# A change to a kernel

A Trainium2 kernel in raw Bass. Each change is traced through the code before it is run; then its result is given, and at the end why.

## The inputs

From the reference program:

~~~python
kernel_name = 'mk_decoder_preln_d2_seqx_r4_e7abf7'
~~~

The reference program's inputs, by name, type and shape:

~~~text
x: float32 [4, 512, 512]
ctx_1024: float32 [4, 512, 256]
L0_attn_in_proj_w: float32 [2048, 512]
L0_attn_conv_w: float32 [1024, 4]
L0_attn_conv_b: float32 [1024]
L0_attn_x_proj_w: float32 [160, 1024]
L0_attn_dt_ln_w: float32 [128]
L0_attn_B_ln_w: float32 [16]
L0_attn_C_ln_w: float32 [16]
L0_attn_dt_proj_w: float32 [1024, 128]
L0_attn_dt_bias: float32 [1024]
L0_attn_A_log: float32 [1024, 16]
L0_attn_D_skip: float32 [1024]
L0_attn_out_proj_w: float32 [512, 1024]
L0_xattn_Wq: float32 [512, 2048]
L0_xattn_Wk: float32 [256, 2048]
L0_xattn_Wv: float32 [256, 2048]
L0_xattn_Wo: float32 [2048, 512]
L0_xattn_gq: float32 [128]
L0_xattn_gk: float32 [128]
L0_ffn_gate_w: float32 [8, 512]
L0_ffn_W: float32 [512, 512]
L0_ffn_atoms: float32 [64, 4096]
L0_ffn_expert_atom_weights: float32 [8, 64]
L0_ffn_importance: float32 [8, 4096]
L0_ffn_mask_idx: int32 [4096]
L1_attn_Wq: float32 [512, 512]
L1_attn_Wk: float32 [512, 512]
L1_attn_Wv: float32 [512, 512]
L1_attn_Wo: float32 [512, 512]
L1_xattn_Wq: float32 [512, 512]
L1_xattn_bq: float32 [512]
L1_xattn_Wk: float32 [256, 512]
L1_xattn_bk: float32 [512]
L1_xattn_Wv: float32 [256, 512]
L1_xattn_bv: float32 [512]
L1_xattn_Wkv_dca: float32 [256, 1024]
L1_xattn_bkv_dca: float32 [1024]
L1_xattn_qn_w: float32 [32]
L1_xattn_qn_b: float32 [32]
L1_xattn_kn_w: float32 [32]
L1_xattn_kn_b: float32 [32]
L1_xattn_kn_dca_w: float32 [32]
L1_xattn_kn_dca_b: float32 [32]
L1_xattn_Wo: float32 [512, 512]
L1_xattn_bo: float32 [512]
L1_ffn_gate_w: float32 [12, 512]
L1_ffn_w1: float32 [12, 64, 512]
L1_ffn_w2: float32 [12, 512, 64]
L1_ffn_w3: float32 [12, 64, 512]
~~~

## The kernel

This version passes the check below. Parts that the changes do not touch are left out, as marked.

~~~python
import math
from contextlib import ExitStack, contextmanager
import numpy as np
import concourse.bass as bass
from concourse import mybir
F32 = mybir.dt.float32
BF16 = mybir.dt.bfloat16
I32 = mybir.dt.int32
U32 = mybir.dt.uint32
ALU = mybir.AluOpType
ACT = mybir.ActivationFunctionType
AX_X = mybir.AxisListType.X
ABSMAX = bass.bass_isa.ReduceOp.absmax
ds = bass.ds
P = 128
NB = 4
S = 512
H = 512
T = NB * S
TT = S // P
HC = H // P
FIRST_SEM = 200
MAGIC = 12582912.0
@contextmanager
def section(nc, *names):
    with ExitStack() as ctx:
        sems = [ctx.enter_context(nc.semaphore(n, num=FIRST_SEM + k)) for k, n in enumerate(names)]
        with nc.Block() as block:
            yield (block, *sems)
        nc.all_engine_barrier(sems_to_clear=range(FIRST_SEM, FIRST_SEM + len(names)))
class Order:
    def __init__(self, eng, sem):
        self.eng, self.sem, self.n = eng, sem, 0
    def after(self, ins):
        ins.then_inc(self.sem, 1)
        self.n += 1
        self.eng.wait_ge(self.sem, self.n)
def flat(ap):
    return ap.rearrange("p a n -> p (a n)")
def spread(ap, n):
    return ap.unsqueeze(1).broadcast_to([ap.shape[0], n, ap.shape[1]])
def along(ap, n):
    return ap.unsqueeze(2).broadcast_to([ap.shape[0], ap.shape[1], n])
def rsqrt(dve, own, r, v, t):
    own.after(dve.tensor_scalar(t.bitcast(I32), v.bitcast(I32), 1, None, ALU.logical_shift_right))
    own.after(dve.tensor_scalar(r.bitcast(I32), t.bitcast(I32), -1.0, float(0x5F3759DF), ALU.mult, ALU.add))
    for _ in range(4):
        own.after(dve.tensor_tensor(t, r, r, ALU.mult))
        own.after(dve.scalar_tensor_tensor(out=t, in0=t, scalar=-0.5, in1=v, op0=ALU.mult, op1=ALU.mult))
        own.after(dve.scalar_tensor_tensor(out=r, in0=t, scalar=1.5, in1=r, op0=ALU.add, op1=ALU.mult))
def constants(nc, ident, identb):
    with section(nc, "const_pool", "const_dve") as (block, s_pool, s_dve):
        @block.gpsimd
        def _(pool):
            pool.memset(ident[:], 0.0).then_inc(s_pool, 1)
            pool.wait_ge(s_pool, 1)
            pool.affine_select(out=ident[:], in_=ident[:], compare_op=ALU.not_equal, fill=1.0, base=0,
                               pattern=[[-1, P]], channel_multiplier=1).then_inc(s_pool, 1)
        @block.vector
# ... lines 60 to 82 stand in the diff
                return xT[:, :, t * P:(t + 1) * P], ps[:, t % R, :].rearrange("p (c t) -> p c t", c=HC)
            @block.vector
            def _(dve):
# ... lines 86 to 92 stand in the diff
                    lo, hi = g * NT // GR, (g + 1) * NT // GR
                    for t in range(lo, hi):
                        ins = dve.bn_stats(st[:, t, :], xa[:, t, :])
                    own.after(ins)
                    for t in range(lo, hi):
                        ins = dve.bn_aggr(mv[:, t, :], st[:, t, :])
                    own.after(ins)
                    own.after(dve.tensor_scalar(rs[:, 0, lo:hi], mv[:, lo:hi, 1], 1e-5, None, ALU.add))
                    rsqrt(dve, own, rs[:, 2, lo:hi], rs[:, 0, lo:hi], rs[:, 1, lo:hi])
                    if quant is not None:
                        own.after(dve.tensor_scalar(rs[:, 2, :], rs[:, 2, :], 1.0 / quant, None, ALU.mult))
                    dve.scalar_tensor_tensor(out=rs[:, 0, lo:hi], in0=mv[:, lo:hi, 0], scalar=-1.0, in1=rs[:, 2, lo:hi],
                                             op0=ALU.mult, op1=ALU.mult).then_inc(s_rs, 1)
                for t in range(NT + 2):
                    if t < NT and quant is not None:
                        rounded(t)
                    if t >= 2 and t - 2 not in by_act:
                        dve.wait_ge(s_tr, t - 1)
                        dve.tensor_copy(*out(t - 2)).then_inc(s_ed, 1)
            @block.scalar
            def _(act):
# ... lines 114 to 138 stand in the diff
S_IN, S_Z, S_U, S_DTLN, S_B, S_C, S_DT, S_Y = 0.05, 0.02, 0.01, 0.02, 0.02, 0.02, 0.01, 0.01
QCH = 2048
PAD = 4
W_IN, W_CONV, W_X, W_DT, W_OUT = range(5)
NG = 2
NCH = NS // NG
TPT = CT
def mamba(nc, A, x_dram, xa, u, gate, owq, dtq, zero, rmw, ident, identb):
    with ExitStack() as ctx:
        def sb(name, shape, dt, c=ctx):
            return c.enter_context(nc.sbuf_tensor(name, shape, dt))
# ... lines 150 to 155 left out
        mx = sb("mx", [P, 8], F32)
# ... lines 157 to 161 left out
        bct = sb("bct", [2 * NS, T], BF16)
        with ExitStack() as c2:
            xwq = sb("xwq", [P, CT, XP], BF16, c2)
            lnw = sb("lnw", [P, XP], F32, c2)
            wq = sb("wq", [P, HC, 2 * DIN], BF16, c2)
            mamba_weights(nc, A, u, gate, dtq, wq, owq, dwq, xwq, cw, cb, dtb, dsk, a_neg, lnw, mx, mxa, winv, wsc, kk, sel)
            hs = sb("hs", [P, CT, NB, PAD + S], BF16, c2)
            with ExitStack() as c3:
                xq = sb("xq", [P, HC, T], BF16, c3)
                table = rmw[0]
                rows = CELLS // 4
# ... lines 173 to 180 left out
def mamba_weights(nc, A, u, gate, dtq, wq, owq, dwq, xwq, cw, cb, dtb, dsk, a_neg, lnw, mx, mxa, winv, wsc, kk, sel):
    raw_in, raw_x, raw_dt, raw_out = raw_weights(u, gate, owq, dtq)
    near = gate[:].rearrange("p c t -> p (c t)").bitcast(F32)[:, 2 * QCH:4 * QCH].rearrange("p (k n) -> p k n", k=2)
    with ExitStack() as ctx:
# ... lines 185 to 188 left out
        with section(nc, "w_ld", "w_ln", "w_mx", "w_mxa", "w_exp", "w_own", "w_pool", "w_inv", "w_near", "w_int",
# ... lines 190 to 192 left out
            def _(sp):
                sp.dma_start(cw[:], A["conv_w"]).then_inc(s_ld, 16)
                sp.dma_start(cb[:], A["conv_b"]).then_inc(s_ld, 16)
                sp.dma_start(dtb[:], A["dt_bias"]).then_inc(s_ld, 16)
                sp.dma_start(dsk[:], A["D_skip"]).then_inc(s_ld, 16)
                sp.dma_start(alog[:], A["A_log"]).then_inc(s_ld, 16)
                sp.wait_ge(s_ld, 80)
            @block.scalar
            def _(act):
                act.dma_start(lnw[:], A["ln_ws"].partition_broadcast(P)).then_inc(s_ln, 16)
                act.wait_ge(s_ln, 16)
                act.wait_ge(s_ld, 80)
                act.activation(a_neg[:], alog[:], ACT.Exp).then_inc(s_exp, 1)
                act.wait_ge(s_inv, 1)
                for i, (w, lo, hi) in enumerate(chunks):
# ... lines 208 to 210 left out
                    act.activation(n, raws[w][:, lo:hi], ACT.Copy, scale=winv[:, w:w + 1], bias=MAGIC).then_inc(s_near, 1)
                    act.wait_ge(s_near, i + 1)
                    act.activation(n, n, ACT.Copy, bias=-MAGIC).then_inc(s_int, 1)
            @block.gpsimd
            def _(pool):
                pool.memset(sel[:], 0.0).then_inc(s_pool, 1)
                pool.wait_ge(s_pool, 1)
                pool.affine_select(out=sel[:], in_=sel[:], compare_op=ALU.not_equal, fill=1.0, base=0,
                                   pattern=[[-1, 2 * NS], [0, P]], channel_multiplier=1)
                pool.wait_ge(s_mx, 1)
                pool.partition_all_reduce(mxa[:], mx[:], P, ABSMAX).then_inc(s_mxa, 1)
            @block.vector
            def _(dve):
                own = Order(dve, s_own)
                own.after(dve.memset(mx[:], 1.0))
                for w in (W_IN, W_X, W_DT, W_OUT, W_CONV):
                    if w == W_CONV:
                        dve.wait_ge(s_ld, 80)
# ... lines 229 to 232 left out
                dve.reciprocal(winv[:], wsc[:]).then_inc(s_inv, 1)
# ... lines 234 to 244 left out
                for i, (w, lo, hi) in enumerate(chunks):
# ... lines 246 to 252 left out
                    dve.tensor_scalar(outs[w][:, lo:hi], n, MAGIC, MAGIC, ALU.add, ALU.subtract).then_inc(s_done, 1)
                dve.wait_ge(s_done, len(chunks))
                dve.tensor_scalar(dsk[:], dsk[:], S_U, None, ALU.mult)
                dve.wait_ge(s_exp, 1)
# ... lines 257 to 263 left out
CPT = 4
def in_proj_conv(nc, xa, xq, wq, hs, u, gate, cw, cb, kk, identb):
# ... lines 266 to 269 left out
    with ExitStack() as ctx:
        ps = ctx.enter_context(nc.psum_tensor("ip_ps", [P, 2, NB * S], F32))
# ... lines 272 to 275 left out
            def _(pool):
                pool.memset(hs[:, :, :, 0:PAD], 0.0)
        with nc.Fori(0, CT // CPT) as turn:
            with section(nc, "ip_mm", "ip_round", "ip_done", "cv_diag_s", "ip_own") as (
# ... lines 280 to 301 left out
                def _(act):
                    for k, (what, i) in enumerate(steps):
# ... lines 304 to 306 left out
                        if what == "conv":
                            ins = act.activation(t[:, k % 2, :], ps[:, k % 2, :], ACT.Silu,
                                                 scale=kk[:, W_CONV:W_CONV + 1], bias=cb[:, ds(turn * CPT + i, 1)])
                        else:
                            ins = act.activation(t[:, k % 2, :], ps[:, k % 2, :], ACT.Copy, scale=kk[:, W_IN:W_IN + 1],
                                                 bias=MAGIC)
# ... lines 313 to 335 left out
def x_proj(nc, u, xwq, bct, dtq, lnw, kk, identb):
    with ExitStack() as ctx:
        def sb(name, shape, dt):
            return ctx.enter_context(nc.sbuf_tensor(name, shape, dt))
        ps = ctx.enter_context(nc.psum_tensor("xp_ps", [P, TT, 512], F32))
# ... lines 341 to 419 left out
def scan(nc, xa, rmw, u, gate, bct, dtq, dwq, dtb, dsk, a_neg, sel, kk, ident):
    with ExitStack() as ctx:
        def sb(name, shape, dt):
            return ctx.enter_context(nc.sbuf_tensor(name, shape, dt))
# ... lines 424 to 434 left out
            def _(dve):
                dve.memset(lift[:, 0:1], 128.0 - MAGIC)
                dve.memset(lift[:, 1:2], 255.0)
                dve.tensor_scalar(dsk[:], dsk[:], 1.0 / (S_U * S_B * S_C), None, ALU.mult)
# ... lines 439 to 447 left out
def scan_prologue(nc, b, ctx, u, gate, bct, dtq, dwq, dtb, sel, kk, bc, v, e, dt, w):
    bp = ctx.enter_context(nc.psum_tensor("bc_ps", [P, 4, S], F32))
    dps = ctx.enter_context(nc.psum_tensor("dt_ps", [P, 4, S], F32))
    with section(nc, "bc_mm", "bc_cp", "dt_mm", "dt_rnd", "dt_t", "dt_v", "dt_av", "dt_e", "dt_ln", "dt_l", "dt_lp",
# ... lines 452 to 454 left out
        def _(pe):
            for j in range(CT):
                if j >= 4:
                    pe.wait_ge(s_rnd, j - 3)
                pe.matmul(dps[:, j % 4, :], dwq[:, j * P:(j + 1) * P], dtq[:, ds(b * S, S)], start=True,
                          stop=True).then_inc(s_dmm, 1)
            for m in range(2 * NS):
                if m >= 4:
                    pe.wait_ge(s_cp, m - 3)
                pe.matmul(bp[:, m % 4, :], sel[:, m, :], bct[:, ds(b * S, S)], start=True, stop=True).then_inc(s_mm, 1)
        @block.scalar
        def _(act):
            for j in range(CT):
                act.wait_ge(s_dmm, j + 1)
                act.activation(v[:, j, :], dps[:, j % 4, :], ACT.Copy, scale=kk[:, W_DT:W_DT + 1],
                               bias=MAGIC).then_inc(s_rnd, 1)
# ... lines 471 to 487 left out
        def _(pool):
            for j in range(CT):
                pool.wait_ge(s_l, j + 1)
                pool.wait_ge(s_ln, j + 1)
                pool.tensor_tensor(dt[:, j, :], dt[:, j, :], w[:, j % 2, :], ALU.add).then_inc(s_lp, 1)
# ... lines 493 to 521 left out
    step = (b * (CT // TPT) + jj) * TPT
# ... lines 523 to 529 left out
        def _(sp):
            for k in range(TPT):
                sp.wait_ge(s_scatter, (step + k + 1) * 16)
                sp.sem_inc(s_go, 1)
# ... lines 534 to 652 left out
        ps = ctx.enter_context(nc.psum_tensor("op_ps", [P, 8, H], F32))
        with section(nc, "op_mm", "op_out", *(f"op_x{b}" for b in range(NB))) as (block, s_mm, s_out, *s_x):
            @block.sync
            def _(sp):
                for b in range(NB):
                    sp.dma_start(xa[:, b * TT:(b + 1) * TT, :], x_dram[:, b * TT:(b + 1) * TT, :]).then_inc(s_x[b], 16)
                for b in range(NB):
                    sp.wait_ge(s_x[b], 16)
            @block.tensor
            def _(pe):
                for t in range(NB * TT):
                    if t >= 8:
                        pe.wait_ge(s_out, t - 7)
                    for c in range(CT):
                        ins = pe.matmul(ps[:, t % 8, :], yq[:, c, t * P:(t + 1) * P], owq[:, c, :],
                                        start=(c == 0), stop=(c == CT - 1))
                    ins.then_inc(s_mm, 1)
            @block.vector
            def _(dve):
                for t in range(NB * TT):
                    if t % TT == 0:
                        dve.wait_ge(s_x[t // TT], 16)
                    dve.wait_ge(s_mm, t + 1)
                    dve.scalar_tensor_tensor(out=xa[:, t, :], in0=ps[:, t % 8, :], scalar=kk[:, W_OUT:W_OUT + 1],
                                             in1=xa[:, t, :], op0=ALU.mult, op1=ALU.add).then_inc(s_out, 1)
# ... lines 678 to 681 left out
def cross0(nc, A, xa, ident):
    with ExitStack() as ctx:
        def sb(name, shape, dt=F32):
            return ctx.enter_context(nc.sbuf_tensor(name, shape, dt))
        xT = sb("c0_xT", [P, HC, T])
        cT = sb("c0_cT", [P, KC, T])
        wq = sb("c0_wq", [P, 2, HC, XD])
        wkv = sb("c0_wkv", [P, 2, KC, 2 * XD])
        wo = sb("c0_wo", [P, 2, H])
# ... lines 691 to 699 left out
        pr = sb("c0_p", [P, TT, S])
        pT = sb("c0_pT", [P, TT, S])
        oT = sb("c0_oT", [P, S])
        sm = sb("c0_sm", [P, 12, TT])
        rk, rqr, ssk, rq, mx, bias, l, rl = (sm[:, i, :] for i in (4, 5, 6, 7, 8, 9, 10, 11))
# ... lines 705 to 708 left out
        ps = ctx.enter_context(nc.psum_tensor("c0_ps", [P, 8, S], F32))
# ... lines 710 to 712 left out
            def _(dve):
                dve.memset(ones[:], 1.0)
                dve.tensor_tensor(gqk[:], g2[:, 0:1], g2[:, 1:2], ALU.mult)
        with nc.Fori(0, XH // TURN) as turn:
            with section(nc, "c0_w1", "c0_w0", "c0_q", "c0_kv", "c0_kT", "c0_ssq", "c0_S", "c0_PT", "c0_O", "c0_y",
# ... lines 718 to 733 left out
                def _(pe):
# ... lines 735 to 756 left out
                    def keys(n):
                        pe.wait_ge(s_ks, n + 1)
                        for j in range(TT):
                            ins = pe.transpose(ps[:, 0, j * P:(j + 1) * P], ks[:, j, :], ident[:])
                        ins.then_inc(s_kT, 1)
# ... lines 762 to 798 left out
                def _(act):
# ... lines 800 to 808 left out
                    def keys(n):
                        act.wait_ge(s_kT, n + 1)
                        act.activation(kT[:], ps[:, 0, :], ACT.Copy).then_inc(s_kTe, 1)
                    project(0)
                    keys(0)
                    for n in range(STEPS):
                        act.wait_ge(s_bias, n + 1)
                        for j in range(TT):
                            ins = act.activation(pr[:, j, :], ps[:, 4 + j, :], ACT.Exp, scale=rq[:, j:j + 1],
                                                 bias=bias[:, j:j + 1], accum_out=l[:, j:j + 1])
# ... lines 819 to 829 left out
                def _(dve):
# ... lines 831 to 843 left out
                    for n in range(STEPS):
# ... lines 845 to 855 left out
                        for j in range(TT):
# ... lines 857 to 859 left out
                            xt = xa[:, b * TT + j, :]
# ... lines 861 to 863 left out
ST = NSP // P
CELLS = H * H
def sparse_table(nc, A, locu, tot, ident, loads):
    with ExitStack() as ctx:
        def sb(name, shape, dt=F32):
            return ctx.enter_context(nc.sbuf_tensor(name, shape, dt))
# ... lines 870 to 875 left out
        wt = sb("sp_wt", [P, ST, NE0])
# ... lines 877 to 889 left out
        with section(nc, "sp_ld", "sp_ldw", "sp_mx", "sp_e", "sp_awn", "sp_tr", "sp_awT", "sp_del", "sp_sig",
# ... lines 891 to 904 left out
            def _(pool):
                pool.iota(spare[:], pattern=[[0, 1]], base=CELLS, channel_multiplier=1,
                          allow_small_or_imprecise_dtypes=True).then_inc(s_sp, 1)
                pool.wait_ge(s_eq, 1)
                pool.affine_select(out=low[:], in_=eq[:], compare_op=ALU.is_gt, fill=0.0, base=0,
                                   pattern=[[0, ST], [-1, P]], channel_multiplier=1).then_inc(s_low, 1)
            @block.scalar
            def _(act):
                act.wait_ge(s_ld, 80)
                act.activation(imp[:], imp[:], ACT.Sigmoid).then_inc(s_sig, 1)
                act.wait_ge(s_mx, 1)
                act.activation(ae[:], aw[:], ACT.Exp, bias=am[:, 1:2], accum_out=am[:, 2:3]).then_inc(s_e, 1)
# ... lines 917 to 930 left out
            def _(dve):
                own = Order(dve, s_own)
                dve.wait_ge(s_ld, 80)
# ... lines 934 to 945 left out
                dve.wait_ge(s_tr, 1)
# ... lines 947 to 951 left out
                dve.wait_ge(s_low, 1)
# ... lines 953 to 961 left out
def experts0(nc, A, table, xa, ident):
    with ExitStack() as ctx:
        def sb(name, shape, dt=F32):
            return ctx.enter_context(nc.sbuf_tensor(name, shape, dt))
        NTT = NB * TT
        xT = sb("e0_xT", [P, HC, T])
        wT = sb("e0_wT", [P, HC, H])
        gw = sb("e0_gw", [P, HC, NE0])
# ... lines 970 to 982 left out
        ps = ctx.enter_context(nc.psum_tensor("e0_ps", [P, 8, H], F32))
        with section(nc, "e0_lgm", "e0_it", "e0_df", "e0_e2", "e0_y", "e0_own") as (
                block, s_lgm, s_it, s_df, s_e2, s_y, s_own):
            @block.gpsimd
            def _(pool):
                pool.iota(it[:], pattern=[[0, NTT], [1, NE0]], base=0, channel_multiplier=0,
                          allow_small_or_imprecise_dtypes=True).then_inc(s_it, 1)
# ... lines 990 to 1004 left out
            def _(act):
                act.wait_ge(s_df, 1)
                act.activation(rw[:, 1, :], rw[:, 0, :], ACT.Exp).then_inc(s_e2, 1)
            @block.vector
            def _(dve):
# ... lines 1010 to 1031 left out
                dve.tensor_tensor(G[:], oh[:, 0], oh[:, 1], ALU.add).then_inc(s_y, NTT)
                for j in range(NTT):
                    dve.wait_ge(s_lgm, j + 2)
                    dve.tensor_tensor(xa[:, j, :], ps[:, j % 7, :], xa[:, j, :], ALU.add).then_inc(s_y, 1)
        with nc.Fori(0, NE0 // 2) as eh:
            with section(nc, "e0_de", "e0_mm", "e0_out") as (block, s_de, s_mm, s_out):
                @block.scalar
                def _(act):
                    for k in range(2):
                        for c in range(HC):
                            src = d[:, c, :].rearrange("p (r e) -> p r e", e=NE0)[:, :, ds(eh * 2 + k, 1)].rearrange("p r a -> p (r a)")
                            act.activation(de[:, k, c, :], src, ACT.Copy).then_inc(s_de, 1)
                @block.tensor
                def _(pe):
                    for k in range(2):
                        for j in range(NTT):
# ... lines 1048 to 1050 left out
                            for c in range(HC):
                                if j == 0:
                                    pe.wait_ge(s_de, k * HC + c + 1)
                                ins = pe.matmul(ps[:, n % 8, :], xT[:, c, j * P:(j + 1) * P], de[:, k, c, :],
# ... lines 1055 to 1057 left out
                def _(dve):
                    for k in range(2):
                        for j in range(NTT):
                            n = k * NTT + j
                            dve.wait_ge(s_mm, n + 1)
                            if n >= NTT:
                                dve.wait_ge(s_out, n - NTT + 1)
                            dve.scalar_tensor_tensor(out=xa[:, j, :], in0=ps[:, n % 8, :],
                                                     scalar=G[:, j, ds(eh * 2 + k, 1)], in1=xa[:, j, :],
                                                     op0=ALU.mult, op1=ALU.add).then_inc(s_out, 1)
HEAD1 = 16
def attn1(nc, A, xa, ident):
# ... lines 1070 to 1177 stand in the diff
LAST = MAIN - (TT - 1) * P
def cross1(nc, A, xa, ident):
    with ExitStack() as ctx:
        def sb(name, shape, dt=F32, c=ctx):
            return c.enter_context(nc.sbuf_tensor(name, shape, dt))
        wo = sb("c1_wo", [P, HC, H])
        xT = sb("c1_xT", [P, HC, T])
        kT = sb("c1_kT", [P, NB, HC, S])
        v = sb("c1_v", [P, NB, TT, H])
        with ExitStack() as c2:
            wq = sb("c1_wq", [P, HC, H], c=c2)
            wkv = sb("c1_wkv", [P, 4, KC, H], c=c2)
            bq = sb("c1_bq", [P, H], c=c2)
            bo = sb("c1_bo", [P, H], c=c2)
            bk = sb("c1_bk", [P, 2, H], c=c2)
            bv = sb("c1_bv", [P, 2, H], c=c2)
            aff = sb("c1_aff", [P, 6], c=c2)
            cT = sb("c1_cT", [P, KC, T], c=c2)
            cl = sb("c1_cl", [P, NB, 2, KC, P], c=c2)
            loads = [(cT[:], A["ctxT"].rearrange("(c p) t -> p c t", p=P)),
                     (wq[:], A["c1_wq"].rearrange("(c p) n -> p c n", p=P)),
                     (wo[:], A["c1_wo"].rearrange("(c p) n -> p c n", p=P)),
# ... lines 1200 to 1209 left out
def qkv1(nc, wq, wkv, bq, bo, bk, bv, aff, xT, cT, cl, kT, v, xa, ident, ctx):
    ps = ctx.enter_context(nc.psum_tensor("q1_ps", [P, 8, S], F32))
# ... lines 1212 to 1219 left out
    with section(nc, "q1_wk", "q1_wq", "q1_cl", "q1_mm", "q1_ev", "q1_sq", "q1_nrm", "q1_T", "q1_te", "q1_own") as (
# ... lines 1221 to 1262 left out
        def _(act):
            def squares(what, b):
                i = TURNS.index((what, b))
                act.wait_ge(s_ev, (UNITS.index((what, b)) + 1) * TT)
# ... lines 1267 to 1269 left out
            def turned(what, b):
                i = TURNS.index((what, b))
                for g in range(HC):
                    act.wait_ge(s_T, i * HC + g + 1)
                    src = ps[:, 4 + g, :]
                    if what == "q":
                        act.activation(xT[:, g, b * S:(b + 1) * S], src, ACT.Identity, scale=aff[:, 0:1],
                                       bias=aff[:, 1:2]).then_inc(s_te, 1)
                    else:
                        act.activation(kT[:, b, g, 0:MAIN], src[:, 0:MAIN], ACT.Identity, scale=aff[:, 2:3],
                                       bias=aff[:, 3:4])
                        act.activation(kT[:, b, g, MAIN:S], src[:, MAIN:S], ACT.Identity, scale=aff[:, 4:5],
                                       bias=aff[:, 5:6]).then_inc(s_te, 1)
# ... lines 1283 to 1290 left out
        def _(pool):
            pool.memset(cl[:, :, 0, :, LAST:P], 0.0)
            pool.memset(cl[:, :, 1, :, 0:LAST], 0.0)
            for b in range(NB):
                end = (b + 1) * S
                pool.tensor_copy(cl[:, b, 0, :, 0:LAST], cT[:, :, end - P:end - DCA])
                ins = pool.tensor_copy(cl[:, b, 1, :, LAST:P], cT[:, :, end - DCA:end])
            ins.then_inc(s_cl, 1)
            for t in range(NB * TT):
                pool.tensor_tensor(xa[:, t, :], xa[:, t, :], bo[:], ALU.add)
        @block.vector
        def _(dve):
            own = Order(dve, s_own)
            def centre(w, n, sig=None):
# ... lines 1305 to 1310 left out
                else:
                    ins.then_inc(sig, 1)
                    dve.wait_ge(sig, 1)
            def taken(what, b):
                n = UNITS.index((what, b))
                if what != "v" and b:
                    dve.wait_ge(s_T, (TURNS.index((what, b)) - 1) * HC)
                for j in range(TT):
                    dve.wait_ge(s_mm, n * TT + j + 1)
                    if what == "q":
                        dst, bias = raws[1][:, j, :], bq[:]
                    elif what == "k":
                        dst, bias = raws[0][:, j, :], bk[:, j // (TT - 1), :]
                    else:
                        dst, bias = v[:, b, j, :], bv[:, j // (TT - 1), :]
                    dve.tensor_tensor(dst, ps[:, j, :], bias, ALU.add).then_inc(s_ev, 1)
# ... lines 1327 to 1346 left out
def heads1(nc, qT, kT, v, wo, xa, ident, ctx):
    RING = 4
    ps = ctx.enter_context(nc.psum_tensor("h1_ps", [P, 8, S], F32))
    pr = ctx.enter_context(nc.sbuf_tensor("h1_p", [P, RING, 2, S], F32))
    pT = ctx.enter_context(nc.sbuf_tensor("h1_pT", [P, 2, 2, TT, P], F32))
    oT = ctx.enter_context(nc.sbuf_tensor("h1_oT", [P, 2, HC, S], F32))
    dc = ctx.enter_context(nc.sbuf_tensor("h1_dc", [P, RING, 2, DCA], F32))
    sm = ctx.enter_context(nc.sbuf_tensor("h1_sm", [P, RING, 4, 2, 2], F32))
    scale = HD ** -0.5
# ... lines 1356 to 1370 left out
    with section(nc, "h1_S", "h1_bias", "h1_exp", "h1_rl", "h1_pd", "h1_T", "h1_ea", "h1_O", "h1_Oe", "h1_Y", "h1_ye",
                 "h1_own") as (block, s_S, s_bias, s_exp, s_rl, s_pd, s_T, s_ea, s_O, s_Oe, s_Y, s_ye, s_own):
        @block.tensor
        def _(pe):
            def scores(s):
                b, g, j, heads = place(s)
                if s >= 2:
                    pe.wait_ge(s_exp, s - 1)
                for i, h in enumerate(heads):
                    rows = slice(h * HD, (h + 1) * HD)
                    ins = pe.matmul(ps[:, 2 * (s % 2) + i, :], qT[rows, g, b * S + j * P:b * S + (j + 1) * P],
                                    kT[rows, b, g, :], start=True, stop=True)
                ins.then_inc(s_S, 1)
# ... lines 1384 to 1392 left out
            def values(s):
# ... lines 1394 to 1426 left out
        def _(act):
# ... lines 1428 to 1431 left out
            for s in range(N + 3):
                if s < N:
# ... lines 1434 to 1437 left out
                    for i in range(2):
                        act.activation(pr[:, q, i, 0:MAIN], ps[:, 2 * (s % 2) + i, 0:MAIN], ACT.Exp, scale=scale,
                                       bias=sm[:, q, 1, 0, i:i + 1], accum_out=sm[:, q, 2, 0, i:i + 1])
# ... lines 1441 to 1451 left out
        def _(dve):
            own = Order(dve, s_own)
            def added(b, j, bank):
                dve.wait_ge(s_Y, b * TT + j + 1)
                xt = xa[:, b * TT + j, :]
                dve.tensor_tensor(xt, ps[:, bank, :], xt, ALU.add).then_inc(s_ye, 1)
# ... lines 1458 to 1484 left out
NTT = NB * TT
def experts1(nc, A, xa, out, ident):
    with ExitStack() as ctx:
        def sb(name, shape, dt=F32, c=ctx):
            return c.enter_context(nc.sbuf_tensor(name, shape, dt))
        xT = sb("e1_xT", [P, HC, T])
        gw = sb("e1_gw", [P, HC, NE1])
# ... lines 1492 to 1501 left out
        ps = ctx.enter_context(nc.psum_tensor("e1_ps", [P, 8, S], F32))
# ... lines 1503 to 1506 left out
        with nc.Fori(0, NB) as g:
            with section(nc, "f1_a", "f1_b", "f1_w", "f1_bs", "f1_ab", "f1_h", "f1_hw", "f1_y", "f1_ye", "f1_out") as (
                    block, s_a, s_b, s_w, s_bs, s_ab, s_h, s_hw, s_y, s_ye, s_out):
                @block.sync
                def _(sp):
                    for j in range(TT):
                        sp.wait_ge(s_ye, j + 1)
                        sp.dma_start(out[:, ds(g * TT + j, 1), :], xa[:, ds(g * TT + j, 1), :]).then_inc(s_out, 16)
                    sp.wait_ge(s_out, 16 * TT)
# ... lines 1516 to 1536 left out
                def _(act):
                    for f in range(FT):
                        act.wait_ge(s_b, f + 1)
                        act.activation(bs[:, f % 2, :], ps[:, 2 + f % 2, :], ACT.Copy).then_inc(s_bs, 1)
                        act.wait_ge(s_ab, f + 1)
                        act.activation(hh[:, f % 2, :], ab[:, f % 2, :], ACT.Silu).then_inc(s_h, 1)
                @block.vector
                def _(dve):
# ... lines 1545 to 1551 left out
                    for j in range(TT):
                        dve.wait_ge(s_y, j + 1)
                        xt = flat(xa[:, ds(g * TT + j, 1), :])
                        dve.tensor_tensor(xt, ps[:, 6 + j % 2, :], xt, ALU.add).then_inc(s_ye, 1)
def route1(nc, gw, WT, sel, xT, ident, ctx):
    def sb(name, shape, dt=F32):
        return ctx.enter_context(nc.sbuf_tensor(name, shape, dt))
    lg = sb("r1_lg", [P, NTT, NE1])
    ex = sb("r1_ex", [P, NTT, NE1])
    sm = sb("r1_sm", [P, 6, NTT])
# ... lines 1562 to 1571 left out
    ps = ctx.enter_context(nc.psum_tensor("r1_ps", [P, 7, S], F32))
    n_all = SLOTS * NTT * NE1
    with section(nc, "r1_lg", "r1_cen", "r1_ex", "r1_it", "r1_tri", "r1_M", "r1_cum", "r1_W", "r1_tr",
# ... lines 1575 to 1593 left out
        def _(pe):
# ... lines 1595 to 1606 left out
            ins.then_inc(s_tr, 1)
        @block.scalar
        def _(act):
            act.wait_ge(s_cen, 1)
            act.activation(ex[:], lg[:], ACT.Exp).then_inc(s_ex, 1)
            act.wait_ge(s_tr, 1)
            act.activation(WT[:].rearrange("e (a t) -> e a t", t=S), ps[0:NE1, 3:7, :], ACT.Copy)
        @block.vector
        def _(dve):
# ... lines 1616 to 1619 left out
            dve.tensor_tensor(lg[:], lg[:], along(sm[:, 0, :], NE1), ALU.subtract).then_inc(s_cen, 1)
# ... lines 1621 to 1655 left out
            dve.tensor_tensor(W[:], M[:, 0:NTT, :], M[:, NTT:2 * NTT, :], ALU.add).then_inc(s_W, 1)
def program(nc, A, out):
    x_dram = A["x"].rearrange("b (j p) c -> p (b j) c", p=P)
    table = nc.dram_tensor("sparse_table", (CELLS + P, NE0), F32, kind="Internal").ap()
    with ExitStack() as ctx:
        ident = ctx.enter_context(nc.sbuf_tensor("ident", [P, P], F32))
# ... lines 1662 to 1672 left out
        xa = ctx.enter_context(nc.sbuf_tensor("xa", [P, NB * TT, H], F32))
        with ExitStack() as c2:
            u = c2.enter_context(nc.sbuf_tensor("u", [P, CT, T], BF16))
            gate = c2.enter_context(nc.sbuf_tensor("gate", [P, CT, T], BF16))
# ... lines 1677 to 1688 left out
                def _(pool):
                    pool.memset(zero[:], 0.0)
# ... lines 1691 to 1696 left out
def _laid_out(inputs):
# ... lines 1698 to 1700 left out
    for n in ("in_proj_w", "x_proj_w", "dt_proj_w", "out_proj_w"):
        d[n + "T"] = c(i["L0_attn_" + n].T)
    for n in ("conv_b", "dt_bias", "D_skip"):
        d[n] = c(i["L0_attn_" + n].reshape(CT, P).T)
# ... lines 1705 to 1708 left out
    d["gqk"] = np.stack([i["L0_xattn_gq"], i["L0_xattn_gk"]], axis=1)
    d["ctxT"] = c(i["ctx_1024"].reshape(T, CC).T)
    d["c0_wq"] = c(i["L0_xattn_Wq"].reshape(HC, P, XH, XD).transpose(2, 1, 0, 3)[again])
    kv = np.stack([i["L0_xattn_Wk"].reshape(KC, P, XH, XD), i["L0_xattn_Wv"].reshape(KC, P, XH, XD)], axis=3)
    d["c0_wkv"] = c(kv.transpose(2, 1, 0, 3, 4).reshape(XH, P, KC, 2 * XD)[again])
    d["c0_wo"] = c(i["L0_xattn_Wo"].reshape(XH, XD, H)[again])
    d["eaw"] = i["L0_ffn_expert_atom_weights"]
    d["atoms"] = i["L0_ffn_atoms"]
    d["importanceT"] = c(i["L0_ffn_importance"].T)
    d["mask_idx"] = i["L0_ffn_mask_idx"]
# ... lines 1719 to 1726 stand in the diff
    k, v = apart(np.concatenate([i["L1_xattn_Wk"], i["L1_xattn_Wv"]], axis=-1))
    kd, vd = i["L1_xattn_Wkv_dca"][:, :H], i["L1_xattn_Wkv_dca"][:, H:]
    d["c1_wkv"] = c(np.stack([k, v, kd, vd]).reshape(4, KC, P, H).transpose(2, 0, 1, 3))
    d["c1_bk"], d["c1_bv"] = (c(x) for x in apart(np.concatenate([i["L1_xattn_bk"], i["L1_xattn_bv"]])))
    d["c1_bkd"], d["c1_bvd"] = c(i["L1_xattn_bkv_dca"][:H]), c(i["L1_xattn_bkv_dca"][H:])
    for n, m in (("wq", "Wq"), ("wo", "Wo"), ("bq", "bq"), ("bo", "bo")):
        d["c1_" + n] = i["L1_xattn_" + m]
    d["c1_aff"] = c(np.stack([np.tile(i["L1_xattn_" + n], HG) for n in ("qn_w", "qn_b", "kn_w", "kn_b", "kn_dca_w",
                                                                        "kn_dca_b")], axis=1))
    d["e1_gwT"] = c(i["L1_ffn_gate_w"].T)
    d["e1_w1T"] = c(i["L1_ffn_w1"].reshape(NE1 * FE, H).T)
    d["e1_w3T"] = c(i["L1_ffn_w3"].reshape(NE1 * FE, H).T)
    d["e1_w2T"] = c(i["L1_ffn_w2"].transpose(0, 2, 1).reshape(NE1 * FE, H))
    return d
def kernel(**inputs):
# ... lines 1742 to 1744 left out
    arrays, A = {}, {}
    for name, a in _laid_out(inputs).items():
        arrays[f"in_{name}_dram"] = a
        A[name] = nc.dram_tensor(f"in_{name}_dram", a.shape, mybir.dt.from_np(a.dtype), kind="ExternalInput").ap()
    out = nc.dram_tensor("out_0_dram", (NB, S, H), F32, kind="ExternalOutput").ap()
# ... lines 1750 to 1752 left out
~~~

## The check

Each version is built for the chip and then run in the instruction-level simulator with its race detector on. The run must end, and the outputs must be finite and agree with the reference within bounds. A version can fail by a data race, a semaphore race, a deadlock, NaN or inf, wrong values, a read of memory that it has not written, or a refusal by the build. The simulator fills memory that was never written with NaN and refuses most reads of bytes that still belong to an earlier tile.

## Change 1, to the kernel above

~~~diff
--- before.py
+++ after.py
@@ -60,23 +60,31 @@
         def _(dve):
             dve.wait_ge(s_pool, 2)
             dve.tensor_copy(identb[:], ident[:])
-def norm_all(nc, tag, xa, xT, ident, quant=None, loads=()):
+def norm_all(nc, tag, xa, xT, ident, quant=None, loads=(), rows=None, gate=None, keep=None):
     NT, R = NB * TT, 4
+    RX = NT if rows is not None or keep is not None else R
     GR = 1 if quant is not None else 2
     by_act = [t for t in range(NT) if (t % 2 if GR == 1 else t < NT // 2)]
     with ExitStack() as ctx:
-        xn = ctx.enter_context(nc.sbuf_tensor(f"xn_{tag}", [P, R, H], F32))
+        xn = keep if keep is not None else ctx.enter_context(nc.sbuf_tensor(f"xn_{tag}", [P, RX, H], F32))
         st = ctx.enter_context(nc.sbuf_tensor(f"st_{tag}", [P, NT, 6], F32))
         mv = ctx.enter_context(nc.sbuf_tensor(f"mv_{tag}", [P, NT, 2], F32))
         rs = ctx.enter_context(nc.sbuf_tensor(f"rs_{tag}", [P, 3, NT], F32))
         ps = ctx.enter_context(nc.psum_tensor(f"nps_{tag}", [P, R, H], F32))
         with section(nc, f"nm_xn_{tag}", f"nm_tr_{tag}", f"nm_own_{tag}", f"nm_rs_{tag}", f"nm_ap_{tag}",
-                     f"nm_ea_{tag}", f"nm_ed_{tag}", f"nm_ld_{tag}") as (
-                block, s_xn, s_tr, s_own, s_rs, s_ap, s_ea, s_ed, s_ld):
+                     f"nm_ea_{tag}", f"nm_ed_{tag}", f"nm_ld_{tag}", f"nm_gw_{tag}", f"nm_row_{tag}") as (
+                block, s_xn, s_tr, s_own, s_rs, s_ap, s_ea, s_ed, s_ld, s_gw, s_row):
             @block.sync
             def _(sp):
+                if gate is not None:
+                    sp.dma_start(gate[0][:], gate[1]).then_inc(s_gw, 16)
                 for dst, src in loads:
                     sp.dma_start(dst, src).then_inc(s_ld, 16)
+                if rows is not None:
+                    for t in range(NT):
+                        sp.wait_ge(s_xn, t + 1)
+                        sp.dma_start(rows[t * P:(t + 1) * P, :], xn[:, t, :]).then_inc(s_row, 16)
+                    sp.wait_ge(s_row, 16 * NT)
                 if loads:
                     sp.wait_ge(s_ld, 16 * len(loads))
             def out(t):
@@ -86,7 +94,7 @@
                 own = Order(dve, s_own)
                 def rounded(t):
                     dve.wait_ge(s_ap, t + 1)
-                    v = xn[:, t % R, :]
+                    v = xn[:, t % RX, :]
                     own.after(dve.tensor_scalar(v, v, -128.0, 127.0, ALU.max, ALU.min))
                     dve.tensor_scalar(v, v, MAGIC, MAGIC, ALU.add, ALU.subtract).then_inc(s_xn, 1)
                 for g in range(GR):
@@ -114,25 +122,41 @@
                 for t in range(NT + 2):
                     if t < NT:
                         act.wait_ge(s_rs, t * GR // NT + 1)
-                        if t >= R:
-                            act.wait_ge(s_tr, t - R + 1)
-                        act.activation(xn[:, t % R, :], xa[:, t, :], ACT.Identity, scale=rs[:, 2, t:t + 1],
+                        if t >= RX:
+                            act.wait_ge(s_tr, t - RX + 1)
+                        act.activation(xn[:, t % RX, :], xa[:, t, :], ACT.Identity, scale=rs[:, 2, t:t + 1],
                                        bias=rs[:, 0, t:t + 1]).then_inc(s_ap if quant is not None else s_xn, 1)
                     if t - 2 in by_act:
                         act.wait_ge(s_tr, t - 1)
                         act.activation(*out(t - 2), ACT.Copy).then_inc(s_ea, 1)
             @block.tensor
             def _(pe):
+                def copied(t):
+                    if t in by_act:
+                        pe.wait_ge(s_ea, by_act.index(t) + 1)
+                    else:
+                        pe.wait_ge(s_ed, len([k for k in range(t + 1) if k not in by_act]))
+                def logits(t):
+                    gw, _, lps = gate
+                    ne = gw.shape[2]
+                    if t == 0:
+                        pe.wait_ge(s_gw, 16)
+                    copied(t)
+                    for c in range(HC):
+                        pe.matmul(lps[:, t * ne:(t + 1) * ne], xT[:, c, t * P:(t + 1) * P], gw[:, c, :],
+                                  start=(c == 0), stop=(c == HC - 1))
                 for t in range(NT):
                     if t >= R:
-                        if t - R in by_act:
-                            pe.wait_ge(s_ea, by_act.index(t - R) + 1)
-                        else:
-                            pe.wait_ge(s_ed, len([k for k in range(t - R + 1) if k not in by_act]))
+                        copied(t - R)
                     pe.wait_ge(s_xn, t + 1)
                     for c in range(HC):
-                        ins = pe.transpose(ps[:, t % R, c * P:(c + 1) * P], xn[:, t % R, c * P:(c + 1) * P], ident[:])
+                        ins = pe.transpose(ps[:, t % R, c * P:(c + 1) * P], xn[:, t % RX, c * P:(c + 1) * P], ident[:])
                     ins.then_inc(s_tr, 1)
+                    if gate is not None and t >= 3:
+                        logits(t - 3)
+                if gate is not None:
+                    for t in range(NT - 3, NT):
+                        logits(t)
 DIN, RK, NS, KW = 1024, 128, 16, 4
 CT = DIN // P
 XP = RK + 2 * NS
@@ -1070,108 +1094,125 @@
     with ExitStack() as ctx:
         def sb(name, shape, dt=F32):
             return ctx.enter_context(nc.sbuf_tensor(name, shape, dt))
-        w = {n: sb(f"a1_{n}", [P, HC, H]) for n in ("wq", "wk", "wv", "wo")}
+        w = {n: sb(f"a1_{n}", [P, HC, H]) for n in ("wq", "wk", "wvT", "wo")}
         xT = sb("a1_xT", [P, HC, T])
-        xs = sb("a1_xs", [P, HC, S])
-        q = sb("a1_q", [P, TT, H])
-        k = sb("a1_k", [P, TT, H])
-        vT = sb("a1_vT", [P, HC, S])
-        pr = sb("a1_p", [P, HC, H])
-        pT = sb("a1_pT", [P, HC, H])
-        o = sb("a1_o", [P, HC, S])
-        sm = sb("a1_sm", [P, 4, HC])
-        mx, bias, l, rl = (sm[:, i, :] for i in range(4))
-        norm_all(nc, "a1", xa, xT, ident, loads=[
-            (w[n][:], A[f"a1_{n}"].rearrange("(c p) n -> p c n", p=P)) for n in ("wq", "wk", "wv", "wo")])
-        with nc.Fori(0, NB) as b:
-            with ExitStack() as c2:
-                ps = c2.enter_context(nc.psum_tensor("a1_ps", [P, 8, S], F32))
-                with section(nc, "a1_mq", "a1_mk", "a1_mv", "a1_mS", "a1_mT", "a1_mO", "a1_mY", "a1_qe", "a1_ke",
-                             "a1_ve", "a1_bias", "a1_exp", "a1_Ta", "a1_Td", "a1_Oe", "a1_own", "a1_sxs") as (
-                        block, s_mq, s_mk, s_mv, s_mS, s_mT, s_mO, s_mY, s_qe, s_ke, s_ve, s_bias, s_exp, s_Ta, s_Td,
-                        s_Oe, s_own, s_xs):
-                    @block.tensor
-                    def _(pe):
-                        for bank, wt, sig in ((0, "wq", s_mq), (4, "wk", s_mk)):
-                            for j in range(TT):
-                                pe.wait_ge(s_xs, j + 1)
-                                for c in range(HC):
-                                    ins = pe.matmul(ps[:, bank + j, :], xs[:, c, j * P:(j + 1) * P], w[wt][:, c, :],
-                                                    start=(c == 0), stop=(c == HC - 1))
-                                ins.then_inc(sig, 1)
-                        for f in range(HC):
-                            pe.wait_ge(s_qe, f + 1)
-                            for c in range(HC):
-                                ins = pe.matmul(ps[:, f, :], w["wv"][:, c, f * P:(f + 1) * P], xs[:, c, :],
-                                                start=(c == 0), stop=(c == HC - 1))
-                            ins.then_inc(s_mv, 1)
-                        pe.wait_ge(s_ke, TT)
-                        for e in range(HC):
-                            for j in range(TT):
-                                ins = pe.matmul(ps[:, 4 + e, :], q[:, j, e * P:(e + 1) * P], k[:, j, :],
-                                                start=(j == 0), stop=(j == TT - 1))
-                            ins.then_inc(s_mS, 1)
-                        for f in range(HC):
-                            pe.wait_ge(s_ve, f + 1)
-                            for e in range(HC):
-                                if f == 0:
-                                    pe.wait_ge(s_exp, e + 1)
-                                ins = pe.transpose(ps[:, f, e * P:(e + 1) * P], pr[:, e, f * P:(f + 1) * P], ident[:])
-                            ins.then_inc(s_mT, 1)
-                        for e in range(HC):
-                            for f in range(HC):
-                                if e == 0:
-                                    pe.wait_ge(s_Ta if f % 2 else s_Td, f // 2 + 1)
-                                ins = pe.matmul(ps[:, 4 + e, :], pT[:, f, e * P:(e + 1) * P], vT[:, f, :],
-                                                start=(f == 0), stop=(f == HC - 1))
-                            ins.then_inc(s_mO, 1)
-                        for j in range(TT):
-                            for e in range(HC):
-                                if j == 0:
-                                    pe.wait_ge(s_Oe, e + 1)
-                                ins = pe.matmul(ps[:, j, :], o[:, e, j * P:(j + 1) * P], w["wo"][:, e, :],
-                                                start=(e == 0), stop=(e == HC - 1))
-                            ins.then_inc(s_mY, 1)
-                    @block.scalar
-                    def _(act):
-                        for j in range(TT):
-                            act.wait_ge(s_mq, j + 1)
-                            act.activation(q[:, j, :], ps[:, j, :], ACT.Copy).then_inc(s_qe, 1)
-                        for f in range(HC):
-                            act.wait_ge(s_mv, f + 1)
-                            act.activation(vT[:, f, :], ps[:, f, :], ACT.Copy).then_inc(s_ve, 1)
-                        for e in range(HC):
-                            act.wait_ge(s_bias, e + 1)
-                            act.activation(pr[:, e, :], ps[:, 4 + e, :], ACT.Exp, scale=HEAD1 ** -0.5,
-                                           bias=bias[:, e:e + 1], accum_out=l[:, e:e + 1]).then_inc(s_exp, 1)
-                        for f in (1, 3):
-                            act.wait_ge(s_mT, f + 1)
-                            act.activation(pT[:, f, :], ps[:, f, :], ACT.Copy).then_inc(s_Ta, 1)
-                    @block.vector
-                    def _(dve):
-                        own = Order(dve, s_own)
-                        for j in range(TT):
-                            dve.tensor_copy(xs[:, :, j * P:(j + 1) * P], xT[:, :, ds(b * S + j * P, P)]).then_inc(s_xs, 1)
-                        for j in range(TT):
-                            dve.wait_ge(s_mk, j + 1)
-                            dve.tensor_copy(k[:, j, :], ps[:, 4 + j, :]).then_inc(s_ke, 1)
-                        for e in range(HC):
-                            dve.wait_ge(s_mS, e + 1)
-                            own.after(dve.tensor_reduce(mx[:, e:e + 1], ps[:, 4 + e, :], AX_X, ALU.max))
-                            dve.tensor_scalar(bias[:, e:e + 1], mx[:, e:e + 1], -(HEAD1 ** -0.5), None,
-                                              ALU.mult).then_inc(s_bias, 1)
-                        dve.wait_ge(s_exp, HC)
-                        own.after(dve.reciprocal(rl, l))
-                        for f in (0, 2):
-                            dve.wait_ge(s_mT, f + 1)
-                            dve.tensor_copy(pT[:, f, :], ps[:, f, :]).then_inc(s_Td, 1)
-                        for e in range(HC):
-                            dve.wait_ge(s_mO, e + 1)
-                            dve.tensor_scalar(o[:, e, :], ps[:, 4 + e, :], rl[:, e:e + 1], None, ALU.mult).then_inc(s_Oe, 1)
-                        for j in range(TT):
-                            dve.wait_ge(s_mY, j + 1)
-                            xt = flat(xa[:, ds(b * TT + j, 1), :])
-                            dve.tensor_tensor(xt, ps[:, j, :], xt, ALU.add)
+        xn = sb("a1_xn", [P, NB * TT, H])
+        mats = sb("a1_mats", [P, 2, 2, HC, H])
+        wor = sb("a1_wor", [P, 2, HC, H])
+        sm = sb("a1_sm", [P, 2, 4, HC])
+        norm_all(nc, "a1", xa, xT, ident, keep=xn, loads=[
+            (w[n][:], A[f"a1_{n}"].rearrange("(c p) n -> p c n", p=P)) for n in ("wq", "wk", "wvT", "wo")])
+        ps = ctx.enter_context(nc.psum_tensor("a1_ps", [P, 8, S], F32))
+        gram, keyed, prob, zed, vo = (mats[:, :, i] for i in (0, 1, 0, 1, 0))
+        with section(nc, "a1_mG", "a1_G", "a1_tr", "a1_low", "a1_mU", "a1_U", "a1_mS", "a1_bias", "a1_exp", "a1_wr", "a1_mZ",
+                     "a1_Z", "a1_mV", "a1_V", "a1_mY", "a1_ye", "a1_own") as (
+                block, s_mG, s_G, s_tr, s_low, s_mU, s_U, s_mS, s_bias, s_exp, s_wr, s_mZ, s_Z, s_mV, s_V, s_mY, s_ye, s_own):
+            @block.tensor
+            def _(pe):
+                def product(b, m, lhs, rhs, sig, lo=0):
+                    for c in range(HC):
+                        ins = pe.matmul(ps[:, 4 * (b % 2) + m, lo:S], lhs(c), rhs(c), start=(c == 0), stop=(c == HC - 1))
+                    ins.then_inc(sig, 1)
+                def grams(b):
+                    for m in range(HC):
+                        if b >= 2:
+                            pe.wait_ge(s_ye, (b - 2) * HC + m + 1)
+                        product(b, m, lambda j: xn[:, b * TT + j, m * P:(m + 1) * P],
+                                lambda j: xn[:, b * TT + j, m * P:S], s_mG, m * P)
+                def mirrored(b):
+                    for m in range(1, HC):
+                        pe.wait_ge(s_G, b * HC + m + 1)
+                        for c in range(m):
+                            ins = pe.transpose(ps[:, 4 * (b % 2) + m, c * P:(c + 1) * P],
+                                               gram[:, b % 2, c, m * P:(m + 1) * P], ident[:])
+                        ins.then_inc(s_tr, 1)
+                def keys(b):
+                    pe.wait_ge(s_G, (b + 1) * HC)
+                    pe.wait_ge(s_low, (b + 1) * (HC - 1))
+                    for m in range(HC):
+                        product(b, m, lambda c: gram[:, b % 2, c, m * P:(m + 1) * P], lambda c: w["wk"][:, c, :], s_mU)
+                def scores(b):
+                    for m in range(HC):
+                        pe.wait_ge(s_U, (b + 1) * HC)
+                        product(b, m, lambda c: w["wq"][:, c, m * P:(m + 1) * P], lambda c: keyed[:, b % 2, c, :], s_mS)
+                def weighed(b):
+                    pe.wait_ge(s_exp, (b + 1) * HC)
+                    pe.wait_ge(s_wr, (b + 1) * HC)
+                    for m in range(HC):
+                        product(b, m, lambda c: prob[:, b % 2, c, m * P:(m + 1) * P], lambda c: wor[:, b % 2, c, :], s_mZ)
+                def values(b):
+                    pe.wait_ge(s_Z, (b + 1) * HC)
+                    for m in range(HC):
+                        product(b, m, lambda c: w["wvT"][:, c, m * P:(m + 1) * P], lambda c: zed[:, b % 2, c, :], s_mV)
+                def outputs(b):
+                    pe.wait_ge(s_V, (b + 1) * HC)
+                    for m in range(HC):
+                        t = b * S + m * P
+                        product(b, m, lambda c: xT[:, c, t:t + P], lambda c: vo[:, b % 2, c, :], s_mY)
+                for b0 in range(0, NB, 2):
+                    for step in (grams, mirrored, keys, scores, weighed, values, outputs):
+                        for b in (b0, b0 + 1):
+                            step(b)
+            @block.scalar
+            def _(act):
+                def copies(b, out, done, sig, lo=lambda m: 0):
+                    for m in range(HC):
+                        act.wait_ge(done, b * HC + m + 1)
+                        act.activation(out[:, b % 2, m, lo(m):S], ps[:, 4 * (b % 2) + m, lo(m):S], ACT.Copy).then_inc(sig, 1)
+                def exps(b):
+                    for m in range(HC):
+                        act.wait_ge(s_bias, b * HC + m + 1)
+                        act.activation(prob[:, b % 2, m, :], ps[:, 4 * (b % 2) + m, :], ACT.Exp, scale=HEAD1 ** -0.5,
+                                       bias=sm[:, b % 2, 1, m:m + 1], accum_out=sm[:, b % 2, 2, m:m + 1]).then_inc(s_exp, 1)
+                for b0 in range(0, NB, 2):
+                    for b in (b0, b0 + 1):
+                        copies(b, gram, s_mG, s_G, lambda m: m * P)
+                    for b in (b0, b0 + 1):
+                        exps(b)
+                    for b in (b0, b0 + 1):
+                        copies(b, zed, s_mZ, s_Z)
+            @block.vector
+            def _(dve):
+                own = Order(dve, s_own)
+                def mirrored(b):
+                    for m in range(1, HC):
+                        dve.wait_ge(s_tr, b * (HC - 1) + m)
+                        dve.tensor_copy(gram[:, b % 2, m, 0:m * P], ps[:, 4 * (b % 2) + m, 0:m * P]).then_inc(s_low, 1)
+                def copies(b, out, done, sig):
+                    for m in range(HC):
+                        dve.wait_ge(done, b * HC + m + 1)
+                        dve.tensor_copy(out[:, b % 2, m, :], ps[:, 4 * (b % 2) + m, :]).then_inc(sig, 1)
+                def maxima(b):
+                    mx, bias = sm[:, b % 2, 0, :], sm[:, b % 2, 1, :]
+                    for m in range(HC):
+                        dve.wait_ge(s_mS, b * HC + m + 1)
+                        own.after(dve.tensor_reduce(mx[:, m:m + 1], ps[:, 4 * (b % 2) + m, :], AX_X, ALU.max))
+                        dve.tensor_scalar(bias[:, m:m + 1], mx[:, m:m + 1], -(HEAD1 ** -0.5), None, ALU.mult).then_inc(s_bias, 1)
+                def scaled(b):
+                    l, rl = sm[:, b % 2, 2, :], sm[:, b % 2, 3, :]
+                    dve.wait_ge(s_exp, (b + 1) * HC)
+                    own.after(dve.reciprocal(rl, l))
+                    if b >= 2:
+                        dve.wait_ge(s_mZ, (b - 1) * HC)
+                    for m in range(HC):
+                        dve.tensor_scalar(wor[:, b % 2, m, :], w["wo"][:, m, :], rl[:, m:m + 1], None, ALU.mult).then_inc(s_wr, 1)
+                def added(b):
+                    for m in range(HC):
+                        dve.wait_ge(s_mY, b * HC + m + 1)
+                        xt = xa[:, b * TT + m, :]
+                        dve.tensor_tensor(xt, ps[:, 4 * (b % 2) + m, :], xt, ALU.add).then_inc(s_ye, 1)
+                for b0 in range(0, NB, 2):
+                    for b in (b0, b0 + 1):
+                        mirrored(b)
+                    for b in (b0, b0 + 1):
+                        copies(b, keyed, s_mU, s_U)
+                    for b in (b0, b0 + 1):
+                        maxima(b)
+                        scaled(b)
+                    for b in (b0, b0 + 1):
+                        copies(b, vo, s_mV, s_V)
+                    for b in (b0, b0 + 1):
+                        added(b)
 NH1, HD, DCA = 16, 32, 16
 MAIN = S - DCA
 HG = P // HD
@@ -1719,8 +1760,9 @@
     d["mask_idxT"] = c(i["L0_ffn_mask_idx"].reshape(ST, P).T)
     d["e0_gwT"] = c(i["L0_ffn_gate_w"].T)
     d["e0_wT"] = c(i["L0_ffn_W"].T)
-    for n in ("q", "k", "v", "o"):
+    for n in ("q", "k", "o"):
         d["a1_w" + n] = i["L1_attn_W" + n]
+    d["a1_wvT"] = c(i["L1_attn_Wv"].T)
     def apart(x):
         x = x.reshape(x.shape[:-1] + (NH1, 2, HD))
         return x[..., 0, :].reshape(x.shape[:-3] + (H,)), x[..., 1, :].reshape(x.shape[:-3] + (H,))
~~~

### Trace

1. Hunks in order.
- `norm_all` head: new arguments `rows`, `gate`, `keep`; `RX`; `xn` may be the caller's tensor; semaphores `s_gw`, `s_row`.
- `rounded`, ACT and PE loops: `xn` is indexed `t % RX`, the PE waits move into `copied`, and `logits` is added.
- `attn1`: the `Fori` goes and four batches are unrolled in one section of 17 semaphores. New tensors are `xn`, `mats`, `wor` and `sm`. Batch b uses banks `4*(b%2)+m`.
- Host: `a1_wvT` = Wv transposed.

2. `norm_all`. Without `keep`, RX = R = 4 and `copied(t - R)` emits the old waits. `gate` and `rows` stay None in the printed calls. With `keep`, RX = 16, so `t >= RX` never holds and each t owns its `xn` slot. The section's barrier precedes attn1's reads of `xn` and `xT`. Semaphores 200 to 216 lie below 256.

3. SBUF per partition, in KiB: w 4×8 = 32, xT 32, xn 32, mats 2×2×4×512×4 B = 32, wor 16, xa 32, for a total of 176 plus under 2 for small tensors. The Trainium skill, "SBUF — State Buffer", gives about 208 usable. The allocations in lines 1662 to 1672 are left out. The old attn1 held 32+32+7×8+32 = 152, so the growth is 24. cross1 holds 8+32×3+8+wkv (4×8×512×4 B = 64, with KC = 8 from the 1024-wide context) plus more, and passes well above this total.

4. Algebra, with X the normalised batch. The old code computes Sc = qᵀk = Wqᵀ(XᵀX)Wk, softmax P, o = diag(rl)·P·vT with vT = WvᵀXᵀ, and y = oᵀWo = X·Wv·Pᵀ·diag(rl)·Wo.
- New: gram = XᵀX, keyed = gramᵀWk, scores = Wqᵀ·keyed.
- wor = diag(rl)Wo, where row e = m·128+p matches `rl[:, m]`. zed = probᵀ·wor.
- vo = wvTᵀ·zed = Wv·zed, and y = X·vo. The result is the same, all in fp32.
- The lambdas run inside `product`, with the current m.

5. Aliases: gram, prob and vo share `mats[:, :, 0]`; keyed and zed share `mats[:, :, 1]`. Writers wait as follows.
- exps(b) overwrites gram after `s_bias` ← `s_mS` (scores). Scores is issued after keys, the last reader of gram. The Trainium skill, "PSUM — Partial Sum Buffer", states that matmuls start and complete in program order.
- zed is written after `s_mZ`, later than scores, the reader of keyed.
- vo is written after `s_mV`, later than weighed.
- gram of b=2 is written after `s_mG` ≥ 9, later than outputs(0) and outputs(1).
- keyed of b=2 is written after `s_mU` ≥ 9, later than values(0).
- `wor` for b=2 waits `s_mZ` ≥ 4, which is weighed(0) complete; b=3 waits for 8.
- `sm` rewrites sit behind `s_mS`, which follows `s_ye`, `s_exp` and `s_wr` waits on PE.

6. Is every gram byte written? ACT writes `[m*P:S]` of row block m. DVE writes `[0:m*P]` for m = 1..3 from the transposes of `gram[c, m block]` with c<m, which equal G[m, c]. keys waits for `s_G` ≥ 4 and `s_low` ≥ 3 for b=0, and 16 and 12 for b=3. All bytes are covered.

7. PSUM, b=0, banks 0 to 3.
- The grams write is read by ACT after `s_mG` ≥ m+1.
- The transposes into bank m wait `s_G` ≥ m+1, which covers ACT's read of that bank and the source blocks c<m. Is a count on `s_G` enough to name them? The same PSUM page states that ScalarE and VectorE queues are strict FIFO, and only ACT increments it.
- DVE reads bank m after `s_tr` ≥ m, for b=1 after 3+m. ACT is done with that bank by then.
- keys overwrites after `s_G` and `s_low`; scores after `s_U` ≥ 4.
- DVE's reduce completes (`own.after`) before `s_bias`, which gates ACT's exp on that bank.
- weighed waits `s_exp` ≥ 4, values waits `s_Z` ≥ 4, outputs waits `s_V` ≥ 4.
- grams(2) for m waits `s_ye` ≥ m+1, and grams(3) waits `s_ye` ≥ 5+m, which is added(1)'s read of bank 4+m.
- Each product opens with `start=(c == 0)` alone in its bank, and the packed transposes do not accumulate.

8. Deadlock? PE order is g0 g1 m0 m1 k0 k1 s0 s1 w0 w1 v0 v1 o0 o1.
- DVE order is mir0 mir1, U0 U1, max0 scaled0 max1 scaled1, V0 V1, add0 add1.
- ACT order is G0 G1 exp0 exp1 Z0 Z1.
- scaled0 needs exp0 ← max0 ← s0 ← U0 ← k0 ← mir0 and G0. DVE reaches U0 after mir1 ← m1 ← G1 ← g1, all earlier on PE than k0.
- w0 needs `s_wr` ≥ 4 from scaled0. w1 needs 8, from scaled1 ← exp1 ← max1 ← s1.
- Z0 follows exp1 on ACT, and exp1 needs no PE step after s1.
- The second pair starts on add0 ← o0. No cycle forms.
- Final counts: 16 for most semaphores, 12 for `s_tr` and `s_low`, and 20 for `s_own`. Each wait is reachable, and each semaphore has one incrementing engine.

9. Same-engine neighbours.
- DVE `reciprocal` → `rl` as a pointer scalar goes through `own.after`, as does reduce → `bias`.
- Rewriting `rl` at b=2 happens after `s_exp` ≥ 12, which lies behind PE's wait on `s_wr` ≥ 4.
- Rewriting `l` by `accum_out` at b=2 lies behind the same PE chain, after the reciprocal of b=0.
- `added` writes distinct `xa` tiles with one PSUM input each. `tensor_scalar` on `wo` and `rl` starts at partition 0.
- The removed per-trip barriers are replaced by the waits in steps 5 and 7.

10. One ordering is implicit. ACT's gram write at b=2 into the bytes DVE wrote as vo(0) is ordered by `s_V` → outputs(0) → g2 → `s_mG`. DVE's lower-triangle write at b=2 follows `s_tr` ≥ 7, a PE transpose issued after outputs(0). Both chains pass through a PE instruction that completes after the readers.

11. Operands: fp32 matmuls have moving widths 512, 384, 256 and 128, each within one bank and starting at 512-byte multiples. Logits are reassociated in fp32. The row maximum is subtracted before Exp, so l ≥ about 1 and `rl` is finite. Rounding should differ only at fp32 level, although the bound itself is not given.

12. No fault was found on any schedule. The riskiest new access is the transpose into bank m while ACT may still copy the Gram block out of it. `pe.wait_ge(s_G, b * HC + m + 1)` closes it, and the reuse of a bank across pairs is closed by `pe.wait_ge(s_ye, (b - 2) * HC + m + 1)`. The remaining doubts are the tolerance after reassociation and the unseen allocations. The forecast is a pass.

Verdict before the run: it passes the check (chance of passing: 85 in 100).

### Result

The version passed the check. It also gave the right result on a Trainium2 chip.

## Why change 1 passed

A near version failed with a data race:

~~~text
PsumBankConflict: PSUM bank conflict (core 0): PE WRITE(a1_ps) and the earlier Activation READ(a1_ps) both use PSUM bank 1, partitions 0-31, and nothing orders them: the earlier instruction is Activation instruction #2081 and engine PE is only synchronized with Activation instructions through #2080.
Prior Instruction I-11779 : ACT Activation wait:S[a1_mG]>=2 out=[dt.float32@a1_mats_set+640:[[8192, 128], [1, 384]]] in=[dt.float32@a1_ps_set+640:[[4096, 128], [1, 384]], 0, 1, 0] func=ActivationFunctionType.Copy  update:S[a1_G]++1
[cut]
~~~

From that version to this one:

~~~diff
--- before.py
+++ after.py
@@ -1122,6 +1122,6 @@
                 def mirrored(b):
                     for m in range(1, HC):
+                        pe.wait_ge(s_G, b * HC + m + 1)
                         for c in range(m):
-                            pe.wait_ge(s_G, b * HC + c + 1)
                             ins = pe.transpose(ps[:, 4 * (b % 2) + m, c * P:(c + 1) * P],
                                                gram[:, b % 2, c, m * P:(m + 1) * P], ident[:])
~~~

The exposed place is `mirrored(b)` on PE. Its transposes write columns `0:m*P` of bank `4 * (b % 2) + m`, while ACT's Gram copy m reads columns `m*P:S` of the same bank. The columns are disjoint, but the Trainium skill, "PSUM — Partial Sum Buffer", states that two engines on one bank and quadrant collide even at different addresses; the message applies the same rule.

ACT alone increments `s_G`, once per copy, so copy m of batch b is complete at `b * HC + m + 1`. The line `pe.wait_ge(s_G, b * HC + m + 1)` waits for that count, which also covers the source blocks c < m.

The near version waited `b * HC + c + 1` with c < m, at most `b * HC + m`: enough for the SBUF sources, one short for the bank. For b = 0, m = 1 it waited for 1 where 2 is needed. The message matches: the prior instruction I-11779 has `wait:S[a1_mG]>=2`, offset 640 = 512 + 128, width 384, bank 1, and PE is synchronized through #2080, one short of #2081. The PE write is not printed; it is likely the transpose m = 1, c = 0.

The trace in hindsight. Steps 7 and 12 decided it: they name `pe.wait_ge(s_G, b * HC + m + 1)` as closing the transpose into bank m, the line the near version lacks. Step 11 holds: the products start at offsets 0, 512, 1024 and 1536 bytes of a bank. Only step 3 is found false. Step 3 rested on left-out allocations and on a guess, KC = 8, which is false: the tensors that cross1 prints, with `xa`, take about 156 + 20×KC KiB per partition, which is 316 for KC = 8, so in about 208 KiB KC is at most 2, `wkv` takes at most 16 KiB, and "passes well above" is not shown. Its growth of 24 also leaves out the 8 KiB `xn` ring that the old `norm_all` held beside the tensors of attn1; the peak grew by 16. The pass settles both open doubts of step 12: the space fits and the reassociated fp32 result is within bounds.

To carry over. When a change has PE write into a PSUM bank that another engine is still copying out of, check that the wait count covers that engine's read of the destination bank, not only the SBUF source blocks; disjoint columns of one bank do not separate the two accesses.
